# A change to a kernel

A Trainium2 kernel in raw Bass. Each change is traced through the code before it is run; then its result is given, and at the end why.

## The inputs

From the reference program:

~~~python
kernel_name = 'mk_decoder_postln_d1_seqx_r4_506d6e'
~~~

The reference program's inputs, by name, type and shape:

~~~text
x: float32 [32, 128, 256]
ctx_1024: float32 [32, 128, 256]
L0_attn_W_xproj: float32 [96, 256]
L0_attn_W_dt: float32 [256, 64]
L0_attn_b_dt: float32 [256]
L0_attn_A_log: float32 [256, 16]
L0_xattn_Wq: float32 [256, 256]
L0_xattn_Wk: float32 [256, 256]
L0_xattn_Wv: float32 [256, 256]
L0_xattn_Wo: float32 [256, 256]
L0_xattn_ln_gamma: float32 [256]
L0_xattn_ln_beta: float32 [256]
L0_ffn_Wg: float32 [256, 8]
L0_ffn_W1: float32 [8, 256, 1024]
L0_ffn_b1: float32 [8, 1024]
L0_ffn_W2: float32 [8, 1024, 256]
L0_ffn_b2: float32 [8, 256]
~~~

## The kernel

This version passes the check below. Parts that the changes do not touch are left out, as marked.

~~~python
from contextlib import ExitStack
import numpy as np
import concourse.bass as bass
from concourse import mybir
F32 = mybir.dt.float32
BF16 = mybir.dt.bfloat16
F32R = mybir.dt.float32r
I32 = mybir.dt.int32
ALU = mybir.AluOpType
ACT = mybir.ActivationFunctionType
AX = mybir.AxisListType
ds = bass.ds
P = 128
BATCH, SEQ, D = 32, 128, 256
T = BATCH * SEQ
KH = D // P
NT = T // P
NS, R = 16, 64
HEADS, DK = 16, 16
EXPERTS, FF = 8, 1024
TOPK = min(max(int(T * 2 / EXPERTS), 1), T)
EPS = 1e-5
ROW = D + EXPERTS
# ... lines 24 to 39 left out
class Scope:
    def __init__(self, nc, ctx, tag):
        self.nc, self.ctx, self.tag = nc, ctx, tag
    def sb(self, name, shape, dt=F32):
        return self.ctx.enter_context(self.nc.sbuf_tensor(f"{self.tag}_{name}", shape, dt))
    def ps(self, name, shape, dt=F32):
        return self.ctx.enter_context(self.nc.psum_tensor(f"{self.tag}_{name}_ps", shape, dt))
    def sem(self, name):
        return self.ctx.enter_context(self.nc.semaphore(f"{self.tag}_{name}"))
def scan_phase(nc, x1, ident, xT_dram, w_proj_dram, w_bc_dram, w_dt_dram, b_dt_dram, a_log_dram, sel_dram):
    with ExitStack() as ctx:
# ... lines 51 to 113 left out
        turned = s.sem("turned")
# ... lines 115 to 120 left out
        with nc.Block() as block:
            @block.sync
            def _(sp):
                sp.dma_start(w_proj[:], w_proj_dram).then_inc(const_loaded, 16)
                sp.dma_start(w_bc[:], w_bc_dram).then_inc(const_loaded, 16)
                sp.dma_start(xT[0][:], xT_dram[:, :, 0:GT]).then_inc(x_loaded[0], 16)
                sp.dma_start(w_dt[:], w_dt_dram).then_inc(const_loaded, 16)
                sp.dma_start(b_dt[:], b_dt_dram).then_inc(const_loaded, 16)
                sp.dma_start(a_log[:], a_log_dram).then_inc(const_loaded, 16)
                sp.dma_start(sel[:], sel_dram).then_inc(const_loaded, 16)
                sp.dma_start(ident[0][:], ident[1]).then_inc(const_loaded, 16)
                sp.dma_start(xT[1][:], xT_dram[:, :, GT:2 * GT]).then_inc(x_loaded[1], 16)
                with sp.Fori(1, GROUPS // 2) as i:
                    for par in range(2):
                        g = 2 * i + par
                        sp.wait_ge(y_started, g - 1)
                        sp.wait_ge(dx_ready, g - 1)
                        sp.dma_start(xT[par][:], xT_dram[:, :, ds(g * GT, GT)]).then_inc(x_loaded[par], 16)
            @block.tensor
            def _(pe):
# ... lines 141 to 233 left out
            def _(act):
# ... lines 235 to 325 left out
            def _(dve):
# ... lines 327 to 406 left out
            def _(pool):
                def step_sizes(i, par, first=False):
# ... lines 409 to 413 left out
                    pool.tensor_tensor(delta[par][:].rearrange("p k b t -> p k (b t)"), z_log[:], z_pos[:], ALU.add).then_inc(delta_ready, 1)
                def outputs(q, n):
# ... lines 416 to 418 left out
                    pool.tensor_tensor(hc[:, n % RING, :, :], state[:, n % RING, :, :],
                                       c_sb[:, n % RING, :].unsqueeze(1).broadcast_to([P, KH, GT]), ALU.mult).then_inc(hc_ready, 1)
# ... lines 421 to 438 left out
class Seq:
    def __init__(self, pair, offset):
        self.pair, self.offset = pair, offset
        self.parity = offset % 2
        self.half = pair + offset // 2
        self.b = 2 * pair + offset
    def plus(self, n):
        return Seq(self.pair, self.offset + n)
def since(eng, sem, count):
# ... lines 448 to 454 stand in the diff
        w_kv = s.sb("w_kv", [P, KH, 2 * D])
        w_o = s.sb("w_o", [P, KH, D])
        w_g = s.sb("w_g", [P, KH, EXPERTS])
        norm = s.sb("norm", [P, 2, KH])
        even_odd = s.sb("even_odd", [P, 2])
        affine = s.sb("affine", [P, 2, 2, KH])
        pick = s.sb("pick", [P, HEADS, P], BF16)
# ... lines 462 to 464 left out
        ctxT = [s.sb(f"ctxT{i}", [P, KH, P]) for i in range(2)]
# ... lines 466 to 522 left out
            step(Seq(0, NT + 1), "D")
        with nc.Block() as block:
            @block.sync
            def _(sp):
# ... lines 527 to 532 stand in the diff
                def spread_queries(q):
                    sp.wait_ge(m["qk_ready"], q.b + 1)
                    for j in range(4):
                        rows = slice(32 * j, 32 * j + 32)
                        sp.dma_start(qz[q.parity][rows, :, 2 * j:2 * j + 2, :], qT[q.parity][rows]).then_inc(qz_moved[q.parity], 16)
                def store(q):
                    sp.wait_ge(m["gate_ready"], q.b + 1)
                    sp.dma_start(table_dram[ds(q.b * SEQ, SEQ), :], row[q.parity][:]).then_inc(row_stored[q.parity], 16)
                    sp.dma_start(acc_dram[ds(q.b * SEQ, SEQ), :], row[q.parity][:, 0:D]).then_inc(row_stored[q.parity], 16)
                def step(q, stages):
                    if "A" in stages:
                        load_ctx(q.plus(1))
                    if "D" in stages:
                        store(q.plus(-2))
                    if "A" in stages:
                        spread_queries(q.plus(1))
                sp.wait_ge(m["set_up"], 7)
                passes(sp, step)
                for r in row_stored:
                    sp.wait_ge(r, 32 * (NT // 2))
            @block.gpsimd
            def _(pool):
                for i in range(2):
                    pool.memset(v1[i][:], 1.0).then_inc(m["set_up"], 1)
                    pool.memset(qz[i][:], 0.0).then_inc(m["set_up"], 1)
                pool.memset(eps[:], EPS).then_inc(m["set_up"], 1)
                pool.memset(neg_top[:], 0.0).then_inc(m["set_up"], 1)
                pool.tensor_copy(ident_bf[:], ident[:]).then_inc(m["set_up"], 1)
                def copy_x1(q):
                    since(pool, m["x1_turned"], q.b - 1)
                    pool.tensor_copy(x1b[q.parity][:], x1[:, ds(GB + q.b, 1), :].rearrange("p o d -> p (o d)")).then_inc(m["x1b_ready"], 1)
                def round_qk(q):
                    pool.wait_ge(m["qk_ready"], q.b + 1)
                    pool.sem_inc(m["qk_seen"], 1)
                    pool.tensor_copy(kb[:], kT[q.parity][:])
                    pool.tensor_copy(qb[:], qT[q.parity][:]).then_inc(m["qkb_ready"], 1)
                def step(q, stages):
                    if "X" in stages:
                        copy_x1(q.plus(2))
                    if "A" in stages:
                        round_qk(q.plus(1))
                copy_x1(Seq(0, 0))
                passes(pool, step)
            @block.tensor
            def _(pe):
# ... lines 578 to 713 left out
            def _(act):
# ... lines 715 to 773 left out
            def _(dve):
# ... lines 775 to 794 left out
                def negate(q):
                    dve.wait_ge(m["top_done"], 4 * (q.b + 1))
                    dve.tensor_scalar(neg_top[:, :, 0:4], top[:].rearrange("p (j h) -> p j h", h=4), -1.0, None, ALU.mult).then_inc(m["neg_ready"], 1)
                def divide(q):
# ... lines 799 to 802 left out
                    dve.tensor_tensor(mix[:], pv[:, :, 0:DK], inv_sum[:].unsqueeze(2).broadcast_to([P, HEADS, DK]),
                                      ALU.mult).then_inc(m["mix_ready"], 1)
                def residual(q):
                    dve.wait_ge(m["o_ready"], q.b + 1)
                    dve.tensor_tensor(res[:], o_ps[:, D:2 * D], x1[:, ds(GB + q.b, 1), :].rearrange("p o d -> p (o d)"),
                                      ALU.add).then_inc(m["res_ready"], 1)
# ... lines 809 to 811 left out
                def normalise(q):
                    dve.wait_ge(m["o_rstd_ready"], q.b + 1)
                    since(dve, row_stored[q.parity], 32 * q.half)
                    dve.tensor_scalar(row[q.parity][:, 0:D], res[:], o_mean[:, 0:1], o_rstd[:, 0:1], ALU.subtract,
                                      ALU.mult).then_inc(m["x2_ready"], 1)
                def sigmoid(q):
                    dve.wait_ge(m["g_exp_ready"], q.b + 1)
                    dve.tensor_scalar(g_den[:], g_exp[:], 1.0, None, ALU.add).then_inc(m["g_den_ready"], 1)
                    dve.wait_ge(m["g_den_ready"], q.b + 1)
                    dve.reciprocal(row[q.parity][:, D:D + EXPERTS], g_den[:])
                    dve.reciprocal(gate_all[:, q.parity, :, ds(q.half, 1)].rearrange("p e o -> p (e o)"), g_den[:]).then_inc(m["gate_ready"], 1)
# ... lines 823 to 842 left out
                        residual(p)
                dve.wait_ge(m["const_loaded"], 16 * consts)
                for i in range(2):
                    for e in range(2):
# ... lines 847 to 872 stand in the diff
        equal = s.sb("equal", [P, J])
        ones = s.sb("ones", [P, J])
        cum = s.sb("cum", [P, J])
        room = s.sb("room", [P, 1])
        start = s.sb("start", [P, 1])
        taken = s.sb("taken", [P, J])
        chosen = s.sb("chosen", [P, J])
        cum2 = s.sb("cum2", [P, J])
        start2 = s.sb("start2", [P, 1])
        slot = s.sb("slot", [P, J])
# ... lines 883 to 889 stand in the diff
        tiles = s.sb("tiles", [P, EXPERTS, 2, LO])
        token = s.sb("token", [HI, EXPERTS, LO], I32)
        gate_ps = s.ps("gate", [P, J])
# ... lines 893 to 899 stand in the diff
        totalled = s.sem("totalled")
        stepped = s.sem("stepped")
        chain = s.sem("chain")
        stage = s.sem("stage")
# ... lines 904 to 908 left out
        hi_ready = s.sem("hi_ready")
        lo_ready = s.sem("lo_ready")
        list_ready = s.sem("list_ready")
        token_ready = s.sem("token_ready")
        list_stored = s.sem("list_stored")
# ... lines 914 to 922 stand in the diff
            @block.tensor
            def _(pe):
# ... lines 925 to 934 stand in the diff
                pe.matmul(count_ps[:, 1:2], before[:], cum[:, J - 1:J], start=True, stop=True).then_inc(starts_ready, 1)
                pe.wait_ge(stage, 8)
                pe.matmul(count_ps[:, 2:3], before[:], cum2[:, J - 1:J], start=True, stop=True).then_inc(starts2_ready, 1)
                pe.wait_ge(stage, 13)
                for h in range(2):
                    for par in range(2):
# ... lines 941 to 949 stand in the diff
                            last = pe.matmul(list_ps[:, e, :], hi_hot[:, col, :], lo_val[:, col, :, :],
                                             start=(par == 0 and c == 0), stop=(par == 1 and c == CH - 1))
# ... lines 952 to 978 stand in the diff
                dve.tensor_scalar(room[:], count_ps[:, 0:1], -1.0, float(TOPK), ALU.mult, ALU.add)
                dve.tensor_copy(start[:], count_ps[:, 1:2]).then_inc(stage, 1)
                dve.wait_ge(stage, 5)
                dve.tensor_scalar(taken[:], cum[:], start[:, 0:1], room[:, 0:1], ALU.add, ALU.is_le).then_inc(stage, 1)
                dve.wait_ge(stage, 6)
# ... lines 984 to 990 stand in the diff
                dve.wait_ge(stage, 9)
                dve.scalar_tensor_tensor(slot[:], cum2[:], start2[:, 0:1], chosen[:], ALU.add, ALU.mult).then_inc(stage, 1)
                dve.wait_ge(stage, 10)
                dve.tensor_scalar(slot_i[:], slot[:], -1.0, None, ALU.add).then_inc(stage, 1)
                dve.wait_ge(stage, 11)
                dve.tensor_scalar(part_i[:, 0, :], slot_i[:], 5, None, ALU.arith_shift_right)
                dve.tensor_scalar(part_i[:, 1, :], slot_i[:], LO - 1, None, ALU.bitwise_and).then_inc(stage, 1)
                dve.wait_ge(stage, 12)
                dve.tensor_copy(part_f[:], part_i[:]).then_inc(stage, 1)
# ... lines 1000 to 1020 stand in the diff
        self.pair, self.number = pair + number // 4, number % 4
        self.parity = self.number // 2
        self.part = self.number % 2
        self.expert = 2 * self.pair + self.parity
# ... lines 1025 to 1049 stand in the diff
        gate = [s.sb(f"gate{i}", [P, ST]) for i in range(2)]
        x_hi = [s.sb(f"x_hi{i}", [P, KH, W], F32R) for i in range(2)]
        x_lo = [s.sb(f"x_lo{i}", [P, KH, W], F32R) for i in range(2)]
        hid = s.sb("hid", [P, 2, W])
        hid_hi = s.sb("hid_hi", [P, RING_H, W], F32R)
        hid_lo = s.sb("hid_lo", [P, RING_H, W], F32R)
        rows = [s.sb(f"rows{i}", [P, HS, D]) for i in range(2)]
        h_ps = [s.ps(f"h{i}", [P, W]) for i in range(2)]
# ... lines 1058 to 1065 stand in the diff
        scattered = [s.sem(f"scattered{i}") for i in range(2)]
        lst_ready = s.sem("lst_ready")
        gate_ready = s.sem("gate_ready")
# ... lines 1069 to 1077 stand in the diff
        hid_ready = s.sem("hid_ready")
        hid_used = s.sem("hid_used")
        biased = s.sem("biased")
# ... lines 1081 to 1091 stand in the diff
                half(Half(0, n))
            with eng.Fori(1, PAIRS - 1) as i:
                for n in range(4):
                    half(Half(i, n))
# ... lines 1096 to 1098 left out
        def has_next_expert(h):
            return not (isinstance(h.pair, int) and h.pair == PAIRS - 1 and h.parity == 1)
        with nc.Block() as block:
            @block.sync
            def _(sp):
# ... lines 1104 to 1113 stand in the diff
                    if not first:
                        sp.wait_ge(rows_ready, ST * (e - 1))
                    sp.dma_start(b2[par][:], b2_dram[ds(e, 1)].broadcast_to([P, D])).then_inc(b2_loaded[par], 16)
                load(0, 0, first=True)
                load(0, 1, first=True)
                with sp.Fori(1, PAIRS) as i:
                    load(i, 0)
                    load(i, 1)
            @block.gpsimd
            def _(pool):
                def gather(pair, par, first=False):
                    e = 2 * pair + par
                    if not first:
                        for part in range(2):
                            pool.wait_ge(scattered[part], 16 * HS * (e - 1))
                        pool.wait_ge(turned, 4 * (e - 1))
                        pool.wait_ge(gate_ready, e - 1)
                    pool.tensor_copy(lst[par][:], lists[:, ds(e, 1), :].rearrange("p o s -> p (o s)")).then_inc(lst_ready, 1)
# ... lines 1132 to 1137 left out
                def scatter(h):
                    for t in range(HS):
# ... lines 1140 to 1145 left out
                        pool.indirect_dma_start(out=acc_dram, out_offset=bass.IndirectOffsetOnAxis(ap=lst[h.parity][:, n:n + 1], axis=0),
                                                in_=rows[h.part][:, t, :], in_offset=None, compute_op=ALU.add
                                                ).then_inc(scattered[h.part], 16)
# ... lines 1149 to 1165 left out
            def _(pe):
# ... lines 1167 to 1173 left out
                def turn(h, k):
                    pe.wait_ge(gathered[h.parity], 16 * ST * (h.pair + 1))
# ... lines 1176 to 1178 left out
                    last.then_inc(turned, 1)
                def first(h, f):
                    if f == 0:
                        pe.wait_ge(x_ready, KH * (h.u + 1))
                        pe.wait_ge(w1_ready, PIECES * (h.expert + 1))
# ... lines 1184 to 1189 left out
                def second(h, f):
                    if f == 0:
                        pe.wait_ge(w2_ready, PIECES * (h.expert + 1))
                        since(pe, biased, 2 * h.u - 2)
                    pe.wait_ge(hid_ready, FT * h.u + f + 1)
# ... lines 1195 to 1214 left out
                turn(Half(0, 0), 1)
                halves(pe, half)
                for f in range(FT - LAG, FT):
                    second(Half(PAIRS - 1, 3), f)
# ... lines 1219 to 1229 stand in the diff
                    since(act, hid_ready, FT * h.u + f - 1)
                    act.wait_ge(h_ready, FT * h.u + f + 1)
                    act.activation(hid[:, f % 2, :], h_ps[f % 2][:], ACT.Gelu, bias=b1[h.parity][:, f:f + 1]).then_inc(gelu_done, 1)
                def round_hidden(h, f):
                    act.wait_ge(gelu_done, FT * h.u + f + 1)
                    since(act, hid_used, FT * h.u + f + 1 - RING_H)
                    act.activation(hid_hi[:, f % RING_H, :], hid[:, f % 2, :], ACT.Copy).then_inc(hid_high, 1)
                def half(h, before=True, after=True):
                    for f in range(FT):
# ... lines 1239 to 1256 stand in the diff
                                      ALU.subtract).then_inc(hid_ready, 1)
                def take_gates(h):
                    dve.wait_ge(gathered[h.parity], 16 * ST * (h.pair + 1))
                    dve.tensor_copy(gate[h.parity][:], xg[h.parity][:, :, ds(D + h.expert, 1)].rearrange("p s o -> p (s o)")).then_inc(gate_ready, 1)
                def split_rows(h, k):
                    dve.wait_ge(turned, KH * h.u + k + 1)
                    dve.tensor_copy(x_hi[h.part][:, k, :], t_ps[k][:]).then_inc(x_high, 1)
                    dve.wait_ge(x_high, KH * h.u + k + 1)
                    dve.tensor_tensor(x_lo[h.part][:, k, :], t_ps[k][:], x_hi[h.part][:, k, :].bitcast(F32), ALU.subtract).then_inc(x_ready, 1)
                def weigh(h):
                    dve.wait_ge(hid_used, FT * (h.u + 1))
                    since(dve, scattered[h.part], 16 * HS * h.expert)
                    dve.wait_ge(b2_loaded[h.parity], 16 * (h.pair + 1))
                    for b in range(2):
                        dve.tensor_tensor(rows[h.part][:, 2 * b:2 * b + 2, :], o_ps[2 * h.part + b][:].rearrange("p (t d) -> p t d", d=D),
                                          b2[h.parity][:].unsqueeze(1).broadcast_to([P, 2, D]), ALU.add).then_inc(biased, 1)
                    dve.wait_ge(gate_ready, h.expert + 1)
                    for t in range(HS):
# ... lines 1275 to 1277 left out
                        dve.tensor_scalar(rows[h.part][:, t, :], rows[h.part][:, t, :], gate[h.parity][:, n:n + 1], None,
                                          ALU.mult).then_inc(rows_ready, 1)
                def half(h, before=True, after=True):
                    for f in range(FT):
# ... lines 1282 to 1288 stand in the diff
                            if h.part == 1:
                                take_gates(h.plus(1))
# ... lines 1291 to 1298 stand in the diff
                halves(dve, half)
                weigh(Half(PAIRS - 1, 3))
def final_phase(nc, acc_dram, out_dram):
    C = 8
    CHUNKS = T // (P * C)
    with ExitStack() as ctx:
# ... lines 1305 to 1308 left out
        part = s.sb("part", [P, 4, C])
# ... lines 1310 to 1314 left out
        loaded = [s.sem(f"loaded{i}") for i in range(2)]
# ... lines 1316 to 1328 left out
        with nc.Block() as block:
            @block.sync
            def _(sp):
                def load(i, par):
                    c = 2 * i + par
                    since(sp, normed, c - 1)
                    sp.dma_start(a[par][:], acc_dram[ds(c * P * C, P * C), :].rearrange("(p t) d -> p t d", t=C)).then_inc(loaded[par], 16)
                both(sp, load)
            @block.scalar
            def _(act):
                def step(i, par):
                    c = 2 * i + par
                    act.wait_ge(moments, 3 * (c + 1))
                    act.activation(lnv[:], var[:], ACT.Ln, bias=eps[:, 0:1]).then_inc(lnv_ready, 1)
                    act.wait_ge(lnv_ready, c + 1)
                    since(act, normed, c)
                    act.activation(rstd[:], lnv[:], ACT.Exp, scale=-0.5).then_inc(rstd_ready, 1)
                    act.wait_ge(normed, c + 1)
                    act.dma_start(out_dram[ds(c * P * C, P * C), :].rearrange("(p t) d -> p t d", t=C), o[par][:]).then_inc(stored[par], 16)
                nc.scalar.preload_act_table_set("natural_log_exp_and_others")
                act.wait_ge(set_up, 1)
                both(act, step)
                for q in stored:
                    act.wait_ge(q, 16 * (CHUNKS // 2))
            @block.vector
            def _(dve):
                def step(i, par):
                    c = 2 * i + par
                    dve.wait_ge(loaded[par], 16 * (i + 1))
                    for t in range(C):
                        last = dve.bn_stats(stats[:, t, :], a[par][:, t, :])
                    last.then_inc(stats_ready, 1)
                    merge_moments(dve, stats, stats_ready, c + 1, part, mean, var, moments, c)
                    dve.wait_ge(rstd_ready, c + 1)
                    since(dve, stored[par], 16 * i)
                    for t in range(C):
                        last = dve.tensor_scalar(o[par][:, t, :], a[par][:, t, :], mean[:, t:t + 1], rstd[:, t:t + 1], ALU.subtract, ALU.mult)
                    last.then_inc(normed, 1)
                dve.memset(eps[:], EPS).then_inc(set_up, 1)
                both(dve, step)
def build(nc, xT, w_proj, w_bc, w_dt, b_dt, a_log, sel, ident_dram, ctxT, w_q, w_kv, w_o, w_g, norm, even_odd, pick,
          bits_i, bits_f, same, before, iota, place, w1, b1, w2, b2, out):
    table = nc.dram_tensor("table", (T, ROW), F32, kind="Internal").ap()
    acc = nc.dram_tensor("acc", (T, D), F32, kind="Internal").ap()
    lists = nc.dram_tensor("lists", (EXPERTS, TOPK), I32, kind="Internal").ap()
    with ExitStack() as ctx:
# ... lines 1375 to 1386 stand in the diff
           L0_ffn_W2, L0_ffn_b2):
    import ml_dtypes
    import concourse.bacc as bacc
    from concourse.bass_utils import run_bass_kernel_spmd
    def halves(a):
        return np.ascontiguousarray(a.reshape(KH, P, -1).transpose(1, 0, 2))
    x = np.asarray(x)
    w_xproj = np.asarray(L0_attn_W_xproj)
    w_bc = np.concatenate([w_xproj[R:]] * 3, axis=0)
    sel = np.zeros((96, 2 * NS, P), ml_dtypes.bfloat16)
# ... lines 1397 to 1403 stand in the diff
    place[:, 0] = np.arange(P)
    for parity in range(2):
        place[:, 1 + parity * 16:1 + (parity + 1) * 16] = 2 * np.arange(16) + parity
    head_of = np.arange(P) // DK % 2
    even_odd = np.stack([head_of == 0, head_of == 1], axis=1).astype(np.float32)
    pick = np.zeros((P, HEADS, P), ml_dtypes.bfloat16)
# ... lines 1410 to 1412 left out
    arrays = {
# ... lines 1414 to 1422 left out
        "w_q": halves(np.asarray(L0_xattn_Wq).T),
        "w_kv": halves(np.concatenate([np.asarray(L0_xattn_Wk).T, np.asarray(L0_xattn_Wv).T], axis=1)),
        "w_o": halves(np.asarray(L0_xattn_Wo).T),
        "w_g": halves(np.asarray(L0_ffn_Wg)),
# ... lines 1427 to 1434 stand in the diff
        "place": place,
        "w1": np.ascontiguousarray(np.asarray(L0_ffn_W1).reshape(EXPERTS, KH, P, FF).transpose(0, 2, 1, 3)),
        "b1": np.ascontiguousarray(np.asarray(L0_ffn_b1).reshape(EXPERTS, FF // P, P).transpose(0, 2, 1)),
        "w2": np.ascontiguousarray(np.asarray(L0_ffn_W2).reshape(EXPERTS, FF // P, P, D).transpose(0, 2, 1, 3)),
# ... lines 1439 to 1446 left out
~~~

## The check

Each version is built for the chip and then run in the instruction-level simulator with its race detector on. The run must end, and the outputs must be finite and agree with the reference within bounds. A version can fail by a data race, a semaphore race, a deadlock, NaN or inf, wrong values, a read of memory that it has not written, or a refusal by the build. The simulator fills memory that was never written with NaN and refuses most reads of bytes that still belong to an earlier tile.

## Change 1, to the kernel above

~~~diff
--- before.py
+++ after.py
@@ -448,7 +448,7 @@
     if not (isinstance(count, int) and count < 1):
         eng.wait_ge(sem, count)
 def attention_phase(nc, x1, ident, gate_all, ctxT_dram, w_q_dram, w_kv_dram, w_o_dram, w_g_dram, norm_dram,
-                    even_odd_dram, pick_dram, table_dram, acc_dram):
+                    even_odd_dram, pick_dram, table_dram, acc_dram, choice):
     with ExitStack() as ctx:
         s = Scope(nc, ctx, "attn")
         w_q = s.sb("w_q", [P, KH, D])
@@ -527,6 +527,7 @@
                 for sbuf, dram in ((w_q, w_q_dram), (w_kv, w_kv_dram), (w_o, w_o_dram), (w_g, w_g_dram),
                                    (norm, norm_dram), (even_odd, even_odd_dram), (pick, pick_dram)):
                     sp.dma_start(sbuf[:], dram).then_inc(m["const_loaded"], 16)
+                choice.load(sp)
                 def load_ctx(q):
                     since(sp, m["kv_ready"], q.b - 1)
                     sp.dma_start(ctxT[q.parity][:], ctxT_dram[:, :, ds(q.b * SEQ, SEQ)]).then_inc(ctx_loaded[q.parity], 16)
@@ -847,26 +848,70 @@
                         dve.tensor_scalar(affine[:, i, e, :], norm[:, i, :], even_odd[:, e:e + 1], None, ALU.mult).then_inc(m["affine_ready"], 1)
                 dve.wait_ge(m["set_up"], 7)
                 passes(dve, step)
-def choose_phase(nc, ident, gate_all, lists_dram, bits_i_dram, bits_f_dram, same_dram, before_dram, iota_dram, place_dram):
+class ChoiceConstants:
+    def __init__(self, s, bits_i, bits_f, same, before, iota, place):
+        self.drams = (bits_i, bits_f, same, before, iota, place)
+        self.bits_i = s.sb("bits_i", list(bits_i.shape), I32)
+        self.bits_f = s.sb("bits_f", list(bits_f.shape))
+        self.same = s.sb("same", [P, P])
+        self.before = s.sb("before", [P, P])
+        self.iota = s.sb("iota", [P, 32])
+        self.place = s.sb("place", [P, 1 + 2 * 16])
+        self.loaded = s.sem("choice_loaded")
+        self.count = 16 * len(self.drams)
+    def load(self, sp):
+        for sbuf, dram in zip((self.bits_i, self.bits_f, self.same, self.before, self.iota, self.place), self.drams):
+            sp.dma_start(sbuf[:], dram).then_inc(self.loaded, 16)
+class Weights:
+    PIECES = 8
+    PIECE = KH * FF // PIECES
+    def __init__(self, s):
+        self.w1 = s.sb("w1", [P, KH * FF])
+        self.w2 = s.sb("w2", [P, FF // P * D])
+        self.w1_hi = [s.sb(f"w1_hi{i}", [P, KH * FF], F32R) for i in range(2)]
+        self.w1_lo = [s.sb(f"w1_lo{i}", [P, KH * FF], F32R) for i in range(2)]
+        self.w2_hi = [s.sb(f"w2_hi{i}", [P, FF // P * D], F32R) for i in range(2)]
+        self.w2_lo = [s.sb(f"w2_lo{i}", [P, FF // P * D], F32R) for i in range(2)]
+        self.w1_loaded = s.sem("w1_loaded")
+        self.w2_loaded = s.sem("w2_loaded")
+        self.w_high = s.sem("w_high")
+        self.w1_ready = s.sem("w1_ready")
+        self.w2_ready = s.sem("w2_ready")
+    def piece(self, number, parity):
+        first = number < self.PIECES
+        stage, hi, lo, loaded, ready = ((self.w1, self.w1_hi, self.w1_lo, self.w1_loaded, self.w1_ready) if first else
+                                        (self.w2, self.w2_hi, self.w2_lo, self.w2_loaded, self.w2_ready))
+        c = slice(number % self.PIECES * self.PIECE, (number % self.PIECES + 1) * self.PIECE)
+        return stage[:, c], hi[parity][:, c], lo[parity][:, c], loaded, ready
+    def round(self, act, pair, parity, number):
+        stage, hi, _, loaded, _ = self.piece(number, parity)
+        act.wait_ge(loaded, 16 * (2 * pair + parity + 1))
+        act.activation(hi, stage, ACT.Copy).then_inc(self.w_high, 1)
+    def rest(self, engine, pair, parity, number):
+        stage, hi, lo, _, ready = self.piece(number, parity)
+        engine.wait_ge(self.w_high, 2 * self.PIECES * (2 * pair + parity) + number + 1)
+        engine.tensor_tensor(lo, stage, hi.bitcast(F32), ALU.subtract).then_inc(ready, 1)
+def choose_phase(nc, ident, gate_all, lists_dram, const, weights, w1_dram, w2_dram):
     CH = P // EXPERTS
     J = T // CH
-    NBITS = 30
+    ROUNDS = 15
     LO = 32
     HI = TOPK // LO
     M = 2 * P
     with ExitStack() as ctx:
         s = Scope(nc, ctx, "choose")
-        bits_i = s.sb("bits_i", [P, NBITS + 1], I32)
-        bits_f = s.sb("bits_f", [P, NBITS])
-        same = s.sb("same", [P, P])
-        before = s.sb("before", [P, P])
-        iota = s.sb("iota", [P, LO])
-        place = s.sb("place", [P, 1 + 2 * 16])
+        bits_i, bits_f, same, before, place = const.bits_i, const.bits_f, const.same, const.before, const.place
+        same_bf = s.sb("same_bf", [P, P], BF16)
+        iota_bf = s.sb("iota_bf", [P, LO], BF16)
+        tile_bf = s.sb("tile_bf", [P, 2 * CH], BF16)
         gate = s.sb("gate", [P, J])
         hit = s.sb("hit", [P, J])
-        count = s.sb("count", [P, 1])
+        count = s.sb("count", [P, 3], BF16)
+        reach = s.sb("reach", [P, 3])
+        digit = s.sb("digit", [P, 1])
         limit = s.sb("limit", [P, 1], I32)
-        trial = s.sb("trial", [P, 1], I32)
+        base = s.sb("base", [P, 3], I32)
+        trial = s.sb("trial", [P, 3], I32)
         gain = s.sb("gain", [P, 1], I32)
         above = s.sb("above", [P, J])
         n_above = s.sb("n_above", [P, 1])
@@ -883,7 +928,7 @@
         slot_i = s.sb("slot_i", [P, J], I32)
         part_i = s.sb("part_i", [P, 2, J], I32)
         part_f = s.sb("part_f", [P, 2, J])
-        turned = s.sb("turned", [P, 2, M])
+        turned = s.sb("turned", [P, 2, M], BF16)
         hi_hot = s.sb("hi_hot", [P, M, HI], BF16)
         lo_hot = s.sb("lo_hot", [P, M, LO], BF16)
         lo_val = s.sb("lo_val", [P, M, 2, LO], BF16)
@@ -893,7 +938,6 @@
         count_ps = s.ps("count", [P, 4])
         turn_ps = s.ps("turn", [P, 2 * M])
         list_ps = s.ps("list", [HI, EXPERTS, 2 * LO])
-        loaded = s.sem("loaded")
         gate_turned = s.sem("gate_turned")
         started = s.sem("started")
         counted = s.sem("counted")
@@ -914,9 +958,8 @@
         with nc.Block() as block:
             @block.sync
             def _(sp):
-                for sbuf, dram in ((same, same_dram), (bits_i, bits_i_dram), (bits_f, bits_f_dram), (before, before_dram),
-                                   (iota, iota_dram), (place, place_dram)):
-                    sp.dma_start(sbuf[:], dram).then_inc(loaded, 16)
+                sp.dma_start(weights.w1[:], w1_dram[0].rearrange("p a b -> p (a b)")).then_inc(weights.w1_loaded, 16)
+                sp.dma_start(weights.w2[:], w2_dram[0].rearrange("p a b -> p (a b)")).then_inc(weights.w2_loaded, 16)
                 sp.wait_ge(token_ready, 1)
                 sp.dma_start(lists_dram.rearrange("e (h l) -> h e l", l=LO), token[:]).then_inc(list_stored, 16)
                 sp.wait_ge(list_stored, 16)
@@ -925,10 +968,11 @@
                 for par in range(2):
                     last = pe.transpose(gate_ps[:, par * P:(par + 1) * P], gate_all[:, par, :, :].rearrange("p e c -> p (e c)"), ident[:])
                 last.then_inc(gate_turned, 1)
-                pe.wait_ge(loaded, 16 * 6)
-                with pe.Fori(0, NBITS) as i:
+                pe.wait_ge(const.loaded, const.count)
+                pe.wait_ge(started, 4)
+                with pe.Fori(0, ROUNDS) as i:
                     pe.wait_ge(counted, i + 1)
-                    pe.matmul(count_ps[:, 0:1], same[:], count[:], start=True, stop=True).then_inc(totalled, 1)
+                    pe.matmul(count_ps[:, 0:3], same_bf[:], count[:], start=True, stop=True).then_inc(totalled, 1)
                 pe.wait_ge(stage, 3)
                 pe.matmul(count_ps[:, 0:1], same[:], n_above[:], start=True, stop=True).then_inc(above_summed, 1)
                 pe.wait_ge(stage, 4)
@@ -941,9 +985,9 @@
                         c = (2 * h + par) * P
                         last = pe.transpose(turn_ps[:, c:c + P], part_f[:, h, par * P:(par + 1) * P], ident[:])
                 last.then_inc(parts_turned, 1)
-                pe.wait_ge(hi_ready, 1)
-                pe.wait_ge(lo_ready, 3)
                 for e in range(EXPERTS):
+                    pe.wait_ge(hi_ready, e // 2 + 1)
+                    pe.wait_ge(lo_ready, 4 * (e // 2 + 1))
                     for par in range(2):
                         for c in range(CH):
                             col = par * P + e * CH + c
@@ -952,27 +996,43 @@
                 last.then_inc(list_ready, 1)
             @block.gpsimd
             def _(pool):
+                pool.wait_ge(const.loaded, const.count)
+                pool.tensor_copy(same_bf[:], same[:]).then_inc(started, 1)
+                pool.tensor_copy(iota_bf[:], const.iota[:]).then_inc(started, 1)
+                pool.tensor_copy(tile_bf[:], place[:, 1:1 + 2 * CH]).then_inc(started, 1)
                 pool.memset(ones[:], 1.0).then_inc(started, 1)
+                for number in range(2 * weights.PIECES):
+                    weights.rest(pool, 0, 0, number)
+            @block.scalar
+            def _(act):
+                for number in range(2 * weights.PIECES):
+                    weights.round(act, 0, 0, number)
             @block.vector
             def _(dve):
                 dve.memset(limit[:], 0)
-                dve.wait_ge(loaded, 16 * 6)
-                dve.tensor_copy(trial[:], bits_i[:, 0:1])
+                dve.wait_ge(const.loaded, const.count)
+                dve.tensor_copy(trial[:], bits_i[:, 0, :])
                 dve.wait_ge(gate_turned, 1)
                 dve.tensor_copy(gate[:], gate_ps[:]).then_inc(stepped, 1)
-                with dve.Fori(0, NBITS) as i:
-                    dve.wait_ge(stepped, i + 1)
-                    dve.tensor_scalar(hit[:], gate[:], trial[:].bitcast(F32), None, ALU.is_ge, ALU.add, accum_out=count[:]).then_inc(counted, 1)
+                with dve.Fori(0, ROUNDS) as i:
+                    dve.wait_ge(stepped, 2 * i + 1)
+                    for j in range(3):
+                        last = dve.tensor_scalar(hit[:], gate[:], trial[:, j:j + 1].bitcast(F32), None, ALU.is_ge, ALU.add,
+                                                 accum_out=count[:, j:j + 1])
+                    last.then_inc(counted, 1)
+                    dve.tensor_tensor(base[:], limit[:].broadcast_to([P, 3]), bits_i[:, ds(i + 1, 1), :].rearrange("p o b -> p (o b)"),
+                                      ALU.bitwise_or).then_inc(chain, 1)
                     dve.wait_ge(totalled, i + 1)
-                    dve.tensor_scalar(gain[:], count_ps[:, 0:1], float(TOPK), bits_f[:, ds(i, 1)], ALU.is_ge, ALU.mult).then_inc(chain, 1)
-                    dve.wait_ge(chain, 2 * i + 1)
-                    dve.tensor_tensor(limit[:], limit[:], gain[:], ALU.bitwise_or).then_inc(chain, 1)
-                    dve.wait_ge(chain, 2 * i + 2)
-                    dve.tensor_tensor(trial[:], limit[:], bits_i[:, ds(i + 1, 1)], ALU.bitwise_or).then_inc(stepped, 1)
-                dve.wait_ge(stepped, NBITS + 1)
-                dve.tensor_scalar(above[:], gate[:], trial[:].bitcast(F32), None, ALU.is_gt, ALU.add, accum_out=n_above[:]).then_inc(stage, 3)
-                dve.tensor_scalar(equal[:], gate[:], trial[:].bitcast(F32), None, ALU.is_equal).then_inc(started, 1)
-                dve.wait_ge(started, 2)
+                    dve.tensor_scalar(reach[:], count_ps[:, 0:3], float(TOPK), None, ALU.is_ge, ALU.add, accum_out=digit[:]).then_inc(chain, 1)
+                    dve.wait_ge(chain, 3 * i + 2)
+                    dve.tensor_scalar(gain[:], digit[:], bits_f[:, ds(i, 1)], None, ALU.mult).then_inc(chain, 1)
+                    dve.wait_ge(chain, 3 * i + 3)
+                    dve.tensor_tensor(trial[:], base[:], gain[:].broadcast_to([P, 3]), ALU.bitwise_or).then_inc(stepped, 1)
+                    dve.tensor_tensor(limit[:], limit[:], gain[:], ALU.bitwise_or).then_inc(stepped, 1)
+                dve.wait_ge(stepped, 2 * ROUNDS + 1)
+                dve.tensor_scalar(above[:], gate[:], trial[:, 0:1].bitcast(F32), None, ALU.is_gt, ALU.add, accum_out=n_above[:]).then_inc(stage, 3)
+                dve.tensor_scalar(equal[:], gate[:], trial[:, 0:1].bitcast(F32), None, ALU.is_equal).then_inc(started, 1)
+                dve.wait_ge(started, 5)
                 dve.tensor_tensor_scan(cum[:], ones[:], equal[:], 0.0, ALU.mult, ALU.add).then_inc(stage, 1)
                 dve.wait_ge(above_summed, 1)
                 dve.wait_ge(starts_ready, 1)
@@ -984,7 +1044,7 @@
                 dve.tensor_tensor(equal[:], equal[:], taken[:], ALU.mult).then_inc(stage, 1)
                 dve.wait_ge(stage, 7)
                 dve.tensor_tensor(chosen[:], above[:], equal[:], ALU.add).then_inc(started, 1)
-                dve.wait_ge(started, 3)
+                dve.wait_ge(started, 6)
                 dve.tensor_tensor_scan(cum2[:], ones[:], chosen[:], 0.0, ALU.mult, ALU.add).then_inc(stage, 1)
                 dve.wait_ge(starts2_ready, 1)
                 dve.tensor_copy(start2[:], count_ps[:, 2:3]).then_inc(stage, 1)
@@ -1000,21 +1060,26 @@
                 dve.wait_ge(parts_turned, 1)
                 dve.tensor_copy(turned[:].rearrange("p h m -> p (h m)"), turn_ps[:]).then_inc(turned_ready, 1)
                 dve.wait_ge(turned_ready, 1)
-                dve.tensor_tensor(lo_hot[:], turned[:, 1, :].unsqueeze(2).broadcast_to([P, M, LO]),
-                                  iota[:].unsqueeze(1).broadcast_to([P, M, LO]), ALU.is_equal).then_inc(lo_ready, 1)
-                dve.tensor_tensor(hi_hot[:], turned[:, 0, :].unsqueeze(2).broadcast_to([P, M, HI]),
-                                  iota[:].unsqueeze(1).broadcast_to([P, M, HI]), ALU.is_equal).then_inc(hi_ready, 1)
-                dve.wait_ge(lo_ready, 1)
-                dve.tensor_scalar(lo_val[:, :, 0, :], lo_hot[:], place[:, 0:1], None, ALU.mult).then_inc(lo_ready, 1)
-                for par in range(2):
-                    for e in range(EXPERTS):
-                        col = par * P + e * CH
-                        last = dve.tensor_tensor(lo_val[:, col:col + CH, 1, :], lo_hot[:, col:col + CH, :],
-                                                 place[:, 1 + par * CH:1 + (par + 1) * CH].unsqueeze(2).broadcast_to([P, CH, LO]), ALU.mult)
-                last.then_inc(lo_ready, 1)
+                by_parity = lambda t: t.rearrange("p (r m) -> p r m", r=2)
+                BLOCK = 2 * CH
+                for b in range(EXPERTS // 2):
+                    cols = slice(b * BLOCK, (b + 1) * BLOCK)
+                    for hot, n, ready in ((lo_hot, 1, lo_ready), (hi_hot, 0, hi_ready)):
+                        dve.tensor_tensor(hot[:].rearrange("p (r m) l -> p r m l", r=2)[:, :, cols, :],
+                                          by_parity(turned[:, n, :])[:, :, cols].unsqueeze(3).broadcast_to([P, 2, BLOCK, LO]),
+                                          iota_bf[:].unsqueeze(1).unsqueeze(1).broadcast_to([P, 2, BLOCK, LO]), ALU.is_equal).then_inc(ready, 1)
+                    dve.wait_ge(lo_ready, 4 * b + 1)
+                    dve.tensor_scalar(lo_val[:].rearrange("p (r m) a l -> p r m a l", r=2)[:, :, cols, 0, :],
+                                      lo_hot[:].rearrange("p (r m) l -> p r m l", r=2)[:, :, cols, :], place[:, 0:1], None, ALU.mult).then_inc(lo_ready, 1)
+                    for par in range(2):
+                        c = slice(par * P + b * BLOCK, par * P + (b + 1) * BLOCK)
+                        dve.tensor_tensor(lo_val[:, c, 1, :].rearrange("p (e c) l -> p e c l", e=2),
+                                          lo_hot[:, c, :].rearrange("p (e c) l -> p e c l", e=2),
+                                          tile_bf[:, par * CH:(par + 1) * CH].unsqueeze(1).unsqueeze(3).broadcast_to([P, 2, CH, LO]),
+                                          ALU.mult).then_inc(lo_ready, 1)
                 dve.wait_ge(list_ready, 1)
                 dve.tensor_copy(tiles[:HI].rearrange("p e a l -> p e (a l)"), list_ps[:]).then_inc(stepped, 1)
-                dve.wait_ge(stepped, NBITS + 2)
+                dve.wait_ge(stepped, 2 * ROUNDS + 2)
                 dve.scalar_tensor_tensor(token[:], tiles[:HI, :, 1, :], float(P), tiles[:HI, :, 0, :], ALU.mult, ALU.add).then_inc(token_ready, 1)
 class Half:
     def __init__(self, pair, number):
@@ -1025,25 +1090,20 @@
         self.u = 4 * self.pair + self.number
     def plus(self, n):
         return Half(self.pair, self.number + n)
-def expert_phase(nc, ident, lists_dram, table_dram, acc_dram, w1_dram, b1_dram, w2_dram, b2_dram):
+def expert_phase(nc, ident, weights, lists_dram, table_dram, acc_dram, w1_dram, b1_dram, w2_dram, b2_dram):
     FT = FF // P
     ST = TOPK // P
     HS = ST // 2
     W = HS * P
-    PIECE = KH * FF // FT
-    PIECES = FT
+    PIECES = weights.PIECES
     LAG = 2
     RING_H = 4
     with ExitStack() as ctx:
         s = Scope(nc, ctx, "expert")
         lists = s.sb("lists", [P, EXPERTS, ST], I32)
         lst = [s.sb(f"lst{i}", [P, ST], I32) for i in range(2)]
-        w1 = s.sb("w1", [P, KH * FF])
-        w2 = s.sb("w2", [P, FT * D])
-        w1_hi = [s.sb(f"w1_hi{i}", [P, KH * FF], F32R) for i in range(2)]
-        w1_lo = [s.sb(f"w1_lo{i}", [P, KH * FF], F32R) for i in range(2)]
-        w2_hi = [s.sb(f"w2_hi{i}", [P, FT * D], F32R) for i in range(2)]
-        w2_lo = [s.sb(f"w2_lo{i}", [P, FT * D], F32R) for i in range(2)]
+        w1_hi, w1_lo, w2_hi, w2_lo = weights.w1_hi, weights.w1_lo, weights.w2_hi, weights.w2_lo
+        w1_ready, w2_ready = weights.w1_ready, weights.w2_ready
         b1 = [s.sb(f"b1{i}", [P, FT]) for i in range(2)]
         b2 = [s.sb(f"b2{i}", [P, D]) for i in range(2)]
         xg = [s.sb(f"xg{i}", [P, ST, ROW]) for i in range(2)]
@@ -1058,8 +1118,6 @@
         o_ps = [s.ps(f"o{i}", [P, 2 * D]) for i in range(4)]
         t_ps = [s.ps(f"t{i}", [P, W]) for i in range(2)]
         lists_loaded = s.sem("lists_loaded")
-        w1_loaded = s.sem("w1_loaded")
-        w2_loaded = s.sem("w2_loaded")
         b1_loaded = [s.sem(f"b1_loaded{i}") for i in range(2)]
         b2_loaded = [s.sem(f"b2_loaded{i}") for i in range(2)]
         gathered = [s.sem(f"gathered{i}") for i in range(2)]
@@ -1069,9 +1127,6 @@
         turned = s.sem("turned")
         x_high = s.sem("x_high")
         x_ready = s.sem("x_ready")
-        w_high = s.sem("w_high")
-        w1_ready = s.sem("w1_ready")
-        w2_ready = s.sem("w2_ready")
         h_ready = s.sem("h_ready")
         gelu_done = s.sem("gelu_done")
         hid_high = s.sem("hid_high")
@@ -1081,11 +1136,6 @@
         rows_ready = s.sem("rows_ready")
         waited = s.sem("waited")
         PAIRS = EXPERTS // 2
-        def weight_piece(e, number, parity):
-            first = number < PIECES
-            stage, hi, lo, loaded = (w1, w1_hi, w1_lo, w1_loaded) if first else (w2, w2_hi, w2_lo, w2_loaded)
-            c = slice(number % PIECES * PIECE, (number % PIECES + 1) * PIECE)
-            return stage[:, c], hi[parity][:, c], lo[parity][:, c], loaded
         def halves(eng, half):
             half(Half(0, 0), before=False)
             for n in range(1, 4):
@@ -1104,10 +1154,11 @@
                 sp.dma_start(lists[:], lists_dram.rearrange("e (p s) -> p e s", s=ST)).then_inc(lists_loaded, 16)
                 def load(pair, par, first=False):
                     e = 2 * pair + par
-                    since(sp, w1_ready, PIECES * e)
-                    sp.dma_start(w1[:], w1_dram[ds(e, 1)].rearrange("o p a b -> (o p) (a b)")).then_inc(w1_loaded, 16)
-                    since(sp, w2_ready, PIECES * e)
-                    sp.dma_start(w2[:], w2_dram[ds(e, 1)].rearrange("o p a b -> (o p) (a b)")).then_inc(w2_loaded, 16)
+                    if not (first and par == 0):
+                        sp.wait_ge(w1_ready, PIECES * e)
+                        sp.dma_start(weights.w1[:], w1_dram[ds(e, 1)].rearrange("o p a b -> (o p) (a b)")).then_inc(weights.w1_loaded, 16)
+                        sp.wait_ge(w2_ready, PIECES * e)
+                        sp.dma_start(weights.w2[:], w2_dram[ds(e, 1)].rearrange("o p a b -> (o p) (a b)")).then_inc(weights.w2_loaded, 16)
                     if not first:
                         sp.wait_ge(gelu_done, 2 * FT * (e - 1))
                     sp.dma_start(b1[par][:], b1_dram[ds(e, 1)].rearrange("o p a -> (o p) a")).then_inc(b1_loaded[par], 16)
@@ -1219,11 +1270,6 @@
             @block.scalar
             def _(act):
                 nc.scalar.preload_act_table_set("gelu_and_others")
-                def round_weights(pair, parity, number):
-                    e = 2 * pair + parity
-                    stage, hi, _, loaded = weight_piece(e, number, parity)
-                    act.wait_ge(loaded, 16 * (e + 1))
-                    act.activation(hi, stage, ACT.Copy).then_inc(w_high, 1)
                 def gelu(h, f):
                     if f == 0:
                         act.wait_ge(b1_loaded[h.parity], 16 * (h.pair + 1))
@@ -1239,18 +1285,11 @@
                         gelu(h, f)
                         if has_next_expert(h):
                             n = h.plus(2)
-                            round_weights(n.pair, n.parity, FT * h.part + f)
+                            weights.round(act, n.pair, n.parity, FT * h.part + f)
                         round_hidden(h, f)
-                for number in range(2 * PIECES):
-                    round_weights(0, 0, number)
                 halves(act, half)
             @block.vector
             def _(dve):
-                def rest_of_weights(pair, parity, number):
-                    e = 2 * pair + parity
-                    stage, hi, lo, _ = weight_piece(e, number, parity)
-                    dve.wait_ge(w_high, 2 * PIECES * e + number + 1)
-                    dve.tensor_tensor(lo, stage, hi.bitcast(F32), ALU.subtract).then_inc(w1_ready if number < PIECES else w2_ready, 1)
                 def rest_of_hidden(h, f):
                     dve.wait_ge(hid_high, FT * h.u + f + 1)
                     dve.tensor_tensor(hid_lo[:, f % RING_H, :], hid[:, f % 2, :], hid_hi[:, f % RING_H, :].bitcast(F32),
@@ -1282,7 +1321,7 @@
                         rest_of_hidden(h, f)
                         if has_next_expert(h):
                             n = h.plus(2)
-                            rest_of_weights(n.pair, n.parity, FT * h.part + f)
+                            weights.rest(dve, n.pair, n.parity, FT * h.part + f)
                         if before and f == LAG:
                             weigh(h.plus(-1))
                         if after and f == 4:
@@ -1291,8 +1330,6 @@
                             split_rows(h.plus(1), 0)
                         if after and f == 6:
                             split_rows(h.plus(1), 1)
-                for number in range(2 * PIECES):
-                    rest_of_weights(0, 0, number)
                 take_gates(Half(0, 0))
                 split_rows(Half(0, 0), 0)
                 split_rows(Half(0, 0), 1)
@@ -1375,12 +1412,15 @@
         s = Scope(nc, ctx, "all")
         ident = s.sb("ident", [P, P])
         gate_all = s.sb("gate_all", [P, 2, EXPERTS, NT // 2])
+        choice = ChoiceConstants(s, bits_i, bits_f, same, before, iota, place)
         with ExitStack() as front:
             x1 = Scope(nc, front, "front").sb("x1", [P, GB + NT, D])
             scan_phase(nc, x1, (ident, ident_dram), xT, w_proj, w_bc, w_dt, b_dt, a_log, sel)
-            attention_phase(nc, x1, ident, gate_all, ctxT, w_q, w_kv, w_o, w_g, norm, even_odd, pick, table, acc)
-        choose_phase(nc, ident, gate_all, lists, bits_i, bits_f, same, before, iota, place)
-        expert_phase(nc, ident, lists, table, acc, w1, b1, w2, b2)
+            attention_phase(nc, x1, ident, gate_all, ctxT, w_q, w_kv, w_o, w_g, norm, even_odd, pick, table, acc, choice)
+        with ExitStack() as back:
+            weights = Weights(Scope(nc, back, "weights"))
+            choose_phase(nc, ident, gate_all, lists, choice, weights, w1, w2)
+            expert_phase(nc, ident, weights, lists, table, acc, w1, b1, w2, b2)
         final_phase(nc, acc, out)
 def kernel(x, ctx_1024, L0_attn_W_xproj, L0_attn_W_dt, L0_attn_b_dt, L0_attn_A_log, L0_xattn_Wq, L0_xattn_Wk,
            L0_xattn_Wv, L0_xattn_Wo, L0_xattn_ln_gamma, L0_xattn_ln_beta, L0_ffn_Wg, L0_ffn_W1, L0_ffn_b1,
@@ -1397,7 +1437,7 @@
     for part in range(3):
         for n in range(2 * NS):
             sel[32 * part + n, n, :] = 1
-    bits = np.array([1 << b for b in range(29, -1, -1)] + [0], np.int32)
+    bits = np.array([[n << shift for n in (1, 2, 3)] for shift in range(28, -1, -2)] + [[0, 0, 0]], np.int32)
     expert_of = np.arange(P) // (P // EXPERTS)
     same = expert_of[:, None] == expert_of[None, :]
     place = np.zeros((P, 1 + NT), np.float32)
@@ -1427,8 +1467,8 @@
         "norm": np.ascontiguousarray(np.stack([np.asarray(a).reshape(KH, P) for a in (L0_xattn_ln_gamma, L0_xattn_ln_beta)]).transpose(2, 0, 1)),
         "even_odd": even_odd,
         "pick": pick,
-        "bits_i": np.tile(bits, (P, 1)),
-        "bits_f": np.tile(bits[:-1].astype(np.float32), (P, 1)),
+        "bits_i": np.tile(bits, (P, 1, 1)),
+        "bits_f": np.tile(bits[:-1, 0].astype(np.float32), (P, 1)),
         "same": same.astype(np.float32),
         "before": (same & (np.arange(P)[:, None] < np.arange(P)[None, :])).astype(np.float32),
         "iota": np.tile(np.arange(32, dtype=np.float32), (P, 1)),
~~~

### Trace

1. The hunks in order.
- `attention_phase` takes `choice`, and its sync engine issues `choice.load(sp)`.
- `ChoiceConstants` holds six SBUF tensors and `choice_loaded`. `Weights` holds stages, hi/lo copies, five semaphores, and `piece`/`round`/`rest`.
- `choose_phase` has 15 rounds of 2 bits. `count` is [P,3] BF16, `same_bf`/`iota_bf`/`tile_bf` are new, and `turned` is BF16.
- Its sync engine loads expert 0's weights. PE waits on `started` 4 and on per-block `hi_ready`/`lo_ready`.
- Pool casts constants and forms expert 0's lo parts. Act rounds expert 0's hi parts.
- The DVE search and the one-hot construction are rewritten.
- `expert_phase` drops its own weights and preamble. `build` nests scopes. The host `bits` array changes.

2. Constants. Six DMAs of 16 give 96, and `self.count = 16 * 6` = 96. PE, Pool and DVE each run `wait_ge(const.loaded, const.count)` before their first read. The tensors live in the outermost scope, so no phase shares their bytes. Only `same`, `before`, `place`, the bit tables and `iota` are read, each under its own name.

3. Host shapes. `bits` has shifts 28, 26, ..., 0 (15 rows) plus a zero row: (16,3). `np.tile(bits, (P,1,1))` gives (128,16,3), and `bits_f` is (128,15). SBUF takes `list(bits_i.shape)`. The last `bits_i[:, ds(i + 1, 1), :]` is index 15, in range.

4. Search values. Round 0 has trials 1, 2, 3 times 2^28. The counts fall as the trial grows, so the sum of `is_ge` flags is the digit 0..3. `gain = digit * bits_f` is at most 3*2^28, exact in fp32 and within int32. Gates are reciprocals of 1+exp, at most 1.0 = 0x3F800000 < 2^30, so 30 bits suffice. `base = limit | bits_i[i+1]` uses the old limit, and `trial = base | gain` adds the digit, which equals new limit | next bits. The last row is zero, so `trial[:, 0:1]` ends as the limit.

5. Is BF16 `count` exact? J = 4096/16 = 256, so a partition's count is at most 256 = 2^8, and every integer up to 256 fits bf16. The products with 0/1 sum in fp32 PSUM. Whether the builder objects to a BF16 `accum_out` with an add is another question: the Trainium skill gives Vector compute as fp32 internally but says nothing of such a check. It stays as a residual risk.

6. Search semaphores. `stepped` starts at 1 from the gate copy. Each round adds 2, so round 0 waits 1, round 1 waits 3, round 14 waits 29, and the exit waits 31 = 2*15+1. The list copy makes 32 = `2 * ROUNDS + 2`. `chain` gets base, digit, gain: 3i+1, 3i+2, 3i+3. The wait for 3i+2 precedes the read of `digit`, and 3i+3 precedes `gain`. `base` is covered by the same count. The next round's reads of `limit` and `trial` follow both stepped increments.

7. Buffers in the loop. `count` for round i+1 is written after DVE waited `totalled` i+1, so PE's read is done. PE overwrites `count_ps[:, 0:3]` only after `counted` i+2, issued after the `chain` and `stepped` waits that cover DVE's PSUM read. `hit` is written three times without a wait. These are write-after-write on one engine with strict FIFO, and no one reads `hit`. `last.then_inc(counted)` stands for three earlier Vector writes: the queue is strict FIFO and the pipeline flushes per op, so all three columns precede the third's completion.

8. Could `started` be met by the wrong increments? Pool gives four. DVE's fifth comes after `stepped` 31, which needs 15 matmuls, each behind PE's `wait_ge(started, 4)`. So PE's 4 can only be Pool's. DVE's 5 and 6 are the full sums. Pool's casts of `iota_bf` and `tile_bf` and the memset of `ones` precede DVE's wait for 5. No cycle appears: Pool needs only const loads for those four.

9. One-hot blocks. BLOCK = 32 columns per parity. `hot` becomes [P,2,128,32] sliced to [P,2,32,32]. The turned view is [P,2,32] unsqueezed and broadcast, and iota gets two zero-step dims. Three free dims fit the three 3-D patterns. Column `par*P + e*16 + c` for e = 2b, 2b+1 lies exactly in `b*32..b*32+31`. `tile_bf[:, par*16 + c]` matches the former `place[:, 1+par*16+c]`. Values: -1..31, 0..31, 0..127, all exact in bf16.

10. Block counts. Each block adds 1 (hot), 1 (place), 2 (tile) to `lo_ready`. DVE waits 4b+1, before reading `lo_hot`. PE for e=0,1 waits 4 and `hi_ready` 1; for e=6,7 it waits 16 and 4. These equal the totals. While PE reads block 0, DVE writes block 1: columns 32..63 and 160..191 against 0..31 and 128..159, disjoint. A detector working on bounding ranges could see overlap, but the addressed bytes do not meet. `list_ps` is read only after `list_ready`.

11. Later PE groups. `count_ps[:, 0:1]`, `1:2`, `2:3` each use start=True and close at once, and a start clears bits, not data. The first write follows `stage` 3, after DVE's last loop read.

12. Expert 0's weights. The choose phase raises each of `w1_loaded` and `w2_loaded` to 16. `round` waits 16*(0+1). `rest` on Pool waits `w_high` number+1, and both operands are SBUF, so Pool's lack of PSUM access is not touched. The lo output is F32R; the skill names no rule against that for Pool. `w1_ready` and `w2_ready` reach 8 each. Semaphores belong to the `back` scope and carry on.

13. Expert phase. `load(0,0,first)` skips the weights but still loads b1 and b2. `load(0,1)` waits `w1_ready` 8, then DMA makes `w1_loaded` 32 = 16*(1+1). Act's first round for expert 1 raises `w_high` to 17, and `rest` on DVE waits 16+0+1 = 17. DVE's increments of `w1_ready` therefore follow Pool's eight through sync, DMA and act, so two incrementing engines do not mix. The same holds for `w2_ready`. The last expert, 7, waits 16*8 on loads: 1 + 7 DMAs.

14. Removed waits. The preamble rounding took only its own `loaded` and `w_high` waits with it, and those stand in the new methods. PE still waits `w1_ready`/`w2_ready` PIECES*(expert+1), with PIECES = 8 = FT.

15. Space. Weights take 80 KiB. In choose, `hi_hot` 16, `lo_hot` 16, `lo_val` 32 and about 20 KiB more give about 165 KiB, below 208. The expert phase gains only the 1.5 KiB of constants. Scan and attention gain the same 1.5 KiB, but their total is left out. PSUM is unchanged.

16. Phase border. The weight DMAs write bytes that belonged to `x1`, which attention reads. Attention's sync stream waits for both `row_stored` totals, and the old choose phase's loads also began at that border. The Block's closing behaviour is not printed. Act uses only Copy here, which every table set holds.

17. Weighing. No certain fault was found. The riskiest new access is PE reading one-hot columns while DVE writes later blocks, closed by `pe.wait_ge(lo_ready, 4 * (e // 2 + 1))` and its `hi_ready` partner. The residual risk is a builder refusal of the BF16 accumulator output. The forecast is a pass.

Verdict before the run: it passes the check (chance of passing: 77 in 100).

### Result

The version failed with a data race.

~~~text
RaceCondition: Single-core race (core 0)
WRITE(choose_hit) without proper synchronization with prior op WRITE(choose_hit) which is DVE instruction #1393, but this WRITE is only synchronized with DVE instructions through #1392.
Prior Instruction I-4644 : DVE TensorScalarPtr wait:S[choose_stepped]>=R[DVE_tmp_4641] out=[dt.float32@choose_hit_set:[[256, 128], [1, 256]], dt.bfloat16@choose_count_set:[[3, 128], [1, 1]]] in=[dt.float32@choose_gate_set:[[256, 128], [1, 256]], dt.float32@choose_trial_set:[[3, 128], [1, 1]]] op0=AluOpType.is_ge reverse0=False op1=AluOpType.add reverse1=False apply_transpose=False is_tensor_scalar_addr=False is_scalar_tensor_tensor=False is_tensor_tensor_scan=False negate_second_output=False 
Current Instruction I-4645 : DVE TensorScalarPtr out=[dt.float32@choose_hit_set:[[256, 128], [1, 256]], dt.bfloat16@choose_count_set+1:[[3, 128], [1, 1]]] in=[dt.float32@choose_gate_set:[[256, 128], [1, 256]], dt.float32@choose_trial_set+1:[[3, 128], [1, 1]]] op0=AluOpType.is_ge reverse0=False op1=AluOpType.add reverse1=False apply_transpose=False is_tensor_scalar_addr=False is_scalar_tensor_tensor=False is_tensor_tensor_scan=False negate_second_output=False 
~~~

## Trying a fix

The message names two Vector writes of `choose_hit`. The prior one, I-4644, is DVE instruction #1393 and writes `choose_count_set`, so it is j = 0. The current one, I-4645, writes `choose_count_set+1`, so it is j = 1, and is synchronized only through #1392. The new `for j in range(3)` loop stores all three flag rows to `hit[:]` with no wait between them. Step 7 saw this and trusted queue order, which the detector does not accept as completion. Each write needs its own bytes or a wait on the write before it. The flags are never read, so three rows of `hit` suffice without new counts. Between rounds, `counted`, `totalled` and `stepped` already order each row's reuse. `reach`, written once per round, needs nothing more.

~~~diff
--- before.py
+++ after.py
@@ -906,5 +906,5 @@
         tile_bf = s.sb("tile_bf", [P, 2 * CH], BF16)
         gate = s.sb("gate", [P, J])
-        hit = s.sb("hit", [P, J])
+        hit = s.sb("hit", [P, 3, J])
         count = s.sb("count", [P, 3], BF16)
         reach = s.sb("reach", [P, 3])
@@ -1018,5 +1018,5 @@
                     dve.wait_ge(stepped, 2 * i + 1)
                     for j in range(3):
-                        last = dve.tensor_scalar(hit[:], gate[:], trial[:, j:j + 1].bitcast(F32), None, ALU.is_ge, ALU.add,
+                        last = dve.tensor_scalar(hit[:, j, :], gate[:], trial[:, j:j + 1].bitcast(F32), None, ALU.is_ge, ALU.add,
                                                  accum_out=count[:, j:j + 1])
                     last.then_inc(counted, 1)
~~~

The three writes of a round now touch disjoint rows and disjoint `count` columns. Before the next round, DVE waits `totalled`, which follows the third write's `counted`, so all rows are complete. The patch adds 2 KiB per partition to about 165 KiB and changes no semaphore count. The remaining risk is a later fault that the first hid, such as the interleaved one-hot blocks; the old kernel's unwaited interleaved `lo_val` writes suggest that the detector compares exact bytes. A pass is likely. Chance of passing: 84 in 100.

The patched version passed the check.

The run confirms that separate rows of `hit` clear the reported race and that no further fault stood behind it for this check; the patched version was not run on a chip. The patch cures the fault for the check, with no added wait and no changed count. It gives up 2 KiB per partition and no part of the change.

## Why change 1 failed

The rule comes from the message: two Vector writes of the same bytes need between them a wait that covers the first, or an explicit drain; queue order alone does not count. It is not a rule for every engine: the matmuls that accumulate into `list_ps[:, e, :]` write the same bytes with no wait between them, and the patched version passes with them. Before the change one such write stood in each round, and the next came after `dve.wait_ge(totalled, i + 1)`, which PE raises only after `counted`. On the chip no wrong value follows (not run): nothing printed reads `hit`, and the `count` columns are disjoint.

On a chip. Only the checker objects to this; by the code and the pages no harm to the result on a chip follows (not run).

The trace in hindsight. Step 7 went wrong. It found the exact place and closed it with "These are write-after-write on one engine with strict FIFO, and no one reads `hit`." That argument bears on the result of a chip, but the check also judges writes whose values are unread. The printed code hinted at this: the DVE search waits on `chain` or `stepped` between its dependent instructions, and the two `part_i` writes, which run without a wait between them, touch different bytes. The Trainium skill, under "VectorE: DVE Perf Modes", also says that the pipeline flush between Vector instructions does not make data visible, so the flush was a weak ground for the order of the three columns. No fault came of that claim about `counted`: the patched version keeps the single increment on `last`. Steps 5 and 17 placed the leftover risk on a refusal of the BF16 accumulator output, yet the failing version reached the race detector and the patched version passes with `count` in BF16.

To carry over. When one Vector instruction in raw code is turned into an unrolled run of several, check every output of each, discarded elementwise results included, for overlap with every earlier one that no wait or explicit drain covers yet: this detector wants such a wait or an explicit drain between two Vector writes of the same bytes.
